# A change to a kernel

A Trainium2 kernel in raw Bass. Each change is traced through the code before it is run; then its result is given, and at the end why.

## The inputs

From the reference program:

~~~python
kernel_name = 'mk_flamingo_gated_d2_seqx_r4_b286a4'
~~~

The reference program's inputs, by name, type and shape:

~~~text
x: float32 [4, 1024, 256]
ctx_1024: float32 [4, 77, 256]
mask_BxS_ff1: float32 [4, 1024]
mask_BxS2_ik0: int32 [4, 77]
g_xattn: float32 [2]
g_ffn: float32 [2]
L0_xattn_Ws: float32 [256, 256]
L0_xattn_W: float32 [256, 256]
L0_xattn_w: float32 [256, 1]
L0_xattn_b: float32 [1, 256]
L0_xattn_Wcw: float32 [1, 256]
L0_xattn_bcw: float32 [1]
L0_xattn_Wcb: float32 [1, 256]
L0_xattn_bcb: float32 [1]
L0_ffn_W: float32 [256, 256]
L0_ffn_b: float32 [256]
L0_ffn_lora_down: float32 [4, 100]
L0_ffn_lora_up: float32 [50, 4]
L0_ffn_down_aux: float32 [100, 256]
L0_ffn_up_aux: float32 [256, 50]
L1_xattn_Wq: float32 [256, 256]
L1_xattn_bq: float32 [256]
L1_xattn_Wk: float32 [256, 256]
L1_xattn_bk: float32 [256]
L1_xattn_Wv: float32 [256, 256]
L1_xattn_bv: float32 [256]
L1_xattn_Wo: float32 [256, 256]
L1_xattn_bo: float32 [256]
L1_ffn_router_w: float32 [16, 256]
L1_ffn_bias: float32 [16]
L1_ffn_gate_w: float32 [16, 256, 256]
L1_ffn_up_w: float32 [16, 256, 256]
L1_ffn_down_w: float32 [16, 256, 256]
L1_ffn_sh_gate_w: float32 [256, 512]
L1_ffn_sh_up_w: float32 [256, 512]
L1_ffn_sh_down_w: float32 [512, 256]
~~~

## The kernel

This version passes the check below. Parts that the changes do not touch are left out, as marked.

~~~python
from contextlib import ExitStack
from dataclasses import dataclass
import numpy as np
import concourse.bass as bass
from concourse import mybir
F32 = mybir.dt.float32
F16 = mybir.dt.float16
I32 = mybir.dt.int32
ALU = mybir.AluOpType
ACT = mybir.ActivationFunctionType
AX = mybir.AxisListType.X
P = 128
D = 256
KC = D // P
B, S, TXT = 4, 1024, 77
TOK = 512
NT = TOK // P
STEPS = B * S // TOK
HALVES = S // TOK
HEADS, DH = 16, 16
HC = P // DH
PAIRS = HC * TXT
PH = PAIRS // 2
PCH = -(-PAIRS // P)
ROWS = [min(P, PAIRS - P * k) for k in range(PCH)]
GRP = -(-TXT // 4)
SL = 4 * GRP
E, NG, EPG, TOPG, TOPK = 16, 4, 4, 2, 4
EX = E + 2
NEG = -1e30
SCALE = 2.5
EPS = 1e-5
HRING = 3
SETS = 2 * GRP
SLOTS = 3 * EX
SOFT, FILM, KV, KVN, X1, LN2, LN2T, LIN, LN3, LN3T, QPROJ, PEAK, PEAKT, SCORES, PV, OT, WO, LN4, LN4T, ROUTE = (
    1, 5, 7, 5, 6, 7, 12, 13, 14, 18, 20, 22, 30, (31, 36), (35, 40), 42, 43, 45, 48, 50)
PEAK_SLOTS = [PEAK + u for u in range(NT * KC)]
SCORE_SLOTS = [first + k // 2 for first in SCORES for k in range(PCH)]
ROUTE_SLOTS = [ROUTE, ROUTE + 2, ROUTE + 3]
CHOOSE = 4
NORM1, NORM1T, FEAT, COPY = 0, 3, 5, 6
PRELUDE = [48, 49, 51, 52, 53]
PRELUDE0 = [42, 43, 45, 47, 53]
PHASES = [NORM1, NORM1 + 1, NORM1T, FEAT, COPY]
BUSY = (10, 12, 18, 20, 31, 32, 33, 36, 37, 42, 48)
BUSY1 = (2, 12, 22, 24, 26, 28, 29, 31, 32, 33, 37)
TANH_SLOTS, TANH_SLOTS1 = ([i for i in range(1, SLOTS - 2) if i not in busy][:SETS] for busy in (BUSY, BUSY1))
KV0 = 20
KV_AT = {0: 0, 1: 1, 2: 2, 7: 3}
AHEAD = [b for s, b in KV_AT.items() if b and s < 2 * b + 1]
class Tile:
    def __init__(self, t):
        self.t, self.half = t, t % HALVES
    def at(self, per, k):
        return self.t * per + k
    def batch_at(self, per, k):
        return self.t // HALVES * per + k
    def batch(self):
        return self.t // HALVES
TILES = [(0, 1), (2, 3), (4, 5), (6,), (7,)]
GROUPS = len(TILES)
PLACED = {ts[-1] + 2: g for g, ts in enumerate(TILES)}
CHUNKS = 2 * NT
BLOCKS_OF = [len(ts) * TOK * TOPK // P + E for ts in TILES]
PAIRS_OF = [n // 2 for n in BLOCKS_OF]
FIRST_R = [sum(PAIRS_OF[:g]) for g in range(GROUPS)]
REGION = [0, 1, 0, 1, 2]
BLOCKS = max(BLOCKS_OF)
REGION_ROWS = [P * max(n for n, at in zip(BLOCKS_OF, REGION) if at == r) for r in range(max(REGION) + 1)]
PIECE = 512
FILL_AT = (1, 2, 4)
WORDS = BLOCKS // 2
IN_XSCAN = len(TILES[0]) * NT
KEPT = STEPS - 2
PLACE = 4
XS = 47
SCATTER = 6
XGRING = 3
COMB = 5
LAST = STEPS + 3
FINAL = 12
SILU, PROD, HIGH, LOW, DOWN, ADD, KEEP, STORE = 1, 2, 3, 5, 8, 9, 10, 11
BEHIND = 2
A_LN2T, A_LN3T, A_OT, A_LN4T, A_Q, A_PEAKT, A_SC = 0, 0, 0, 0, 1, 0, 0
D_LN2T, D_LIN, D_LN3T, D_Q, D_QLO, D_PEAK, D_SC, D_PV, D_OT, D_WO, D_LN4T = 0, 1, 0, 1, 1, 0, 0, 0, 1, 1, 0
P_SC = 1
D_SOFT, A_EXP, D_EXP, A_FILM, D_FILM = 0, 0, 0, 0, 0
D_COPY = 0
ADD_LAG = 9
ROWS_RING = 6
COMB_AT = [(6 * SLOTS, 5), (8 * SLOTS, 5), (10 * SLOTS, 5), (11 * SLOTS, 3)]
def chunks(g):
    return [t * NT + j for t in TILES[g] for j in range(NT)]
def columns(g):
    return (0, CHUNKS) if len(TILES[g]) == 2 else (TILES[g][0] % 2 * NT, (TILES[g][0] % 2 + 1) * NT)
def last_unit(g):
    return OF_R[FIRST_R[g] + PAIRS_OF[g] - 1]
@dataclass
class Unit:
    n: int
    at: int
    routed: bool
    tile: int = 0
    e: int = 0
    f: int = 0
    g: int = 0
    pair: int = 0
    r: int = 0
    entries: tuple = ()
    y_ps: tuple = ()
    y_used: tuple = ()
    bank: int = 0
    stored: int = 0
    late: bool = False
    kept: int = 0
def plan():
    units = []
    nxt = [0] * GROUPS
    def routed(s, u, g):
        p = nxt[g]
        nxt[g] += 1
        units.append(Unit(len(units), s * SLOTS + 3 * u, True, g=g, pair=p, r=FIRST_R[g] + p))
    for s in range(2, LAST + 1):
        for u in range(6, 10):
            if s - 2 < STEPS:
                j = u - 6
                units.append(Unit(len(units), s * SLOTS + 3 * u, False, tile=s - 2, e=E + j // 2, f=j % 2))
        for u in range(18 if s > STEPS else 16):
            if 6 <= u < 10 and s - 2 < STEPS:
                continue
            left = [g for g in range(GROUPS) if nxt[g] < PAIRS_OF[g] and (s, u) >= (TILES[g][-1] + 2, 12)]
            if left:
                routed(s, u, left[0])
# ... lines 135 to 138 left out
    for n, v in enumerate(units):
# ... lines 140 to 142 left out
        elif v.f:
            v.entries = (entries,)
        entries += len(v.entries)
        v.bank = len(freed)
        v.late = v.routed and v.at >= LATE
        if v.routed or v.f:
# ... lines 149 to 167 left out
LATE = STEPS * SLOTS
UNITS, FREED = plan()
FIRST_LATE = min(v.n for v in UNITS if v.at >= LATE)
START = {v.at: v for v in UNITS}
OF_R = {v.r: v for v in UNITS if v.routed}
OF_S = {(v.tile, v.e, v.f): v for v in UNITS if not v.routed}
ENTRIES = [(v, b) for v in UNITS for b in range(len(v.entries))]
def began(T, lag):
    return START.get(T - lag)
def hid_free(v):
    return v.y_ps[1] if v.y_ps else UNITS[v.n + 1].y_ps[1]
def entry_free(n):
    v, b = ENTRIES[n]
    return v.y_ps[b] if v.routed else v.y_ps[1]
def rho_by(s, i):
    return s * SETS + len([at for at in tanh_slots(Tile(s)) if at + BEHIND <= i])
def scatter_slot(n, s):
    return SCATTER + (n // 4 * 3 if s < STEPS else n // 2)
def ups_by(T):
    return len([v for v in UNITS if v.at + 1 <= T])
def group_stored(g):
    return [max([v.stored for v in UNITS if v.routed and v.g <= g and 4 * v.late + v.n % 4 == n], default=0) for n in range(8)]
def tanh_slots(st):
    return TANH_SLOTS1 if st.t == 1 else TANH_SLOTS
def on_dve(last, st):
    return st.t <= last
def preludes(i, sc):
    if sc is None or sc.t == STEPS - 1:
        return []
    slots = PRELUDE if sc.t else PRELUDE0
    return [(phase, Tile(sc.t + 1)) for phase, at in zip(PHASES, slots) if at == i]
class Chain:
    def __init__(self, eng, sem):
        self.eng, self.sem, self.n = eng, sem, 0
    def link(self, ins):
        ins.then_inc(self.sem, 1)
        self.n += 1
        self.eng.wait_ge(self.sem, self.n)
def build(nc, a, out):
    ctx = ExitStack()
    with ctx:
        ctx.enter_context(nc.allow_non_contiguous_dma(reason="small vectors and matrices, once"))
        def sb(name, shape, dt=F32):
            return ctx.enter_context(nc.sbuf_tensor(name, shape, dt))
        def sem(name):
            return ctx.enter_context(nc.semaphore(name))
        gate_hi, gate_lo, up_hi, up_lo = (sb(n, [P, EX, KC, D], F16) for n in
                                          ("gate_hi", "gate_lo", "up_hi", "up_lo"))
        down_dram = nc.dram_tensor("down_split", [EX, P, 2 * KC * D], F16, kind="Internal").ap()
        xs_dram = [nc.dram_tensor(f"xs_rows{n}", [rows, 2 * D], F16, kind="Internal").ap() for n, rows in enumerate(REGION_ROWS)]
        y_dram = [nc.dram_tensor(f"y_rows{n}", [BLOCKS_OF[n] * P, D], F32, kind="Internal").ap() for n in range(GROUPS)]
        x_part = nc.dram_tensor("x_part", [STEPS, P, NT * D], F32, kind="Internal").ap()
        down = sb("down", [P, 4, 2, KC, D], F16)
        w_dram = nc.dram_tensor("w_split", [4, P, 2 * KC * D], F16, kind="Internal").ap()
# ... lines 222 to 271 left out
        before = sb("before", [P, P], F16)
# ... lines 273 to 325 left out
        kv_dram = [nc.dram_tensor(f"kv_rows{b}", [P, 2 * KC * (PAIRS + PCH * P)], F16, kind="Internal").ap() for b in AHEAD]
# ... lines 327 to 331 left out
        def store_rows(eng, v):
            rows = y_dram[v.g][v.pair * 2 * P:(v.pair + 1) * 2 * P, :].rearrange("(b p) d -> p b d", p=P)
            eng.dma_start(rows, y_rows(v).rearrange("p (b d) -> p b d", b=2)).then_inc(y_stored[4 * v.late + v.n % 4], 16)
        def y_rows(v):
            return y_late[v.n % 4] if v.late else y_out[v.n % 4]
        stage = [tile[:, n, :] for n in range(2)]
        stage += [down[:, n].rearrange("p a b c -> p (a b c)").bitcast(F32) for n in range(4)]
        stage += [xg[:, n].rearrange("p a b -> p (a b)").bitcast(F32) for n in range(2)]
        small_stage = [xs[:, h, 2 * n:2 * n + 2].rearrange("p t d -> p (t d)").bitcast(F32) for h in range(2) for n in range(2)]
        small_stage += [t[:, :, :].rearrange("p k t -> p (k t)").bitcast(F32) for t in (eT_hi, eT_lo)]
        RING = len(stage)
        wq_tmp, wo_tmp = (t[:, :, :].rearrange("p k t -> p (k t)").rearrange("p (h k d) -> p h k d", h=2, k=KC) for t in (qT_hi, qT_lo))
        psF = ctx.enter_context(nc.psum_tensor("psF", [P, 3, 512], F32))
        psE = ctx.enter_context(nc.psum_tensor("psE", [P, 3, 512], F32))
        psY = ctx.enter_context(nc.psum_tensor("psY", [P, 2, 512], F32))
        RHO = 2
        consts = sem("consts")
        x_loaded = [sem("x_loaded0"), sem("x_loaded1")]
        xscan_loaded = sem("xscan_loaded")
        part_stored = [sem("part_stored0"), sem("part_stored1")]
        xc_loaded = [sem("xc_loaded0"), sem("xc_loaded1")]
        xc_stored = [sem("xc_stored0"), sem("xc_stored1")]
        gathered, added, final_stored = sem("gathered"), sem("added"), sem("final_stored")
        rows_got = [sem(f"rows_got{n}") for n in range(ROWS_RING)]
        w_stored, w_lin_loaded, w_scan_loaded = sem("w_stored"), sem("w_lin_loaded"), sem("w_scan_loaded")
        xs_hi, xs_done = sem("xs_hi"), sem("xs_done")
        sel_ready, pos_ps, pos_read = sem("sel_ready"), sem("pos_ps"), sem("pos_read")
        slots_ready, ids_ready, scattered = sem("slots_ready"), sem("ids_ready"), sem("scattered")
        zero_filled = sem("zero_filled")
        xg_loaded = [sem(f"xg_loaded{n}") for n in range(XGRING)]
        y_stored = [sem(f"y_stored{n}") for n in range(8)]
        place_chain, add_chain = sem("place_chain"), sem("add_chain")
        ctx_loaded, text_loaded, wc_loaded, lora_loaded, rows_loaded = (
            sem(n) for n in ("ctx_loaded", "text_loaded", "wc_loaded", "lora_loaded", "rows_loaded"))
        small_loaded = [sem(f"small_loaded{n}") for n in range(6)]
        stage_loaded = [sem(f"stage_loaded{n}") for n in range(RING)]
        split_done = sem("split_done")
        down_stored = [sem(f"down_stored{n}") for n in range(4)]
        setup_pe, setup_dve, setup_act, setup_chain, pool_chain = (
            sem(n) for n in ("setup_pe", "setup_dve", "setup_act", "setup_chain", "pool_chain"))
        ctx8_ready, kv_ps, kv_hi, kv_lo, kv_chain = (
            sem(n) for n in ("ctx8_ready", "kv_ps", "kv_hi", "kv_lo", "kv_chain"))
        xn_scan, xT_scan, hi_scan, lo_scan = (sem(n) for n in ("xn_scan", "xT_scan", "hi_scan", "lo_scan"))
        feat_ready = sem("feat_ready")
        scan_chain = sem("scan_chain")
        xn_ready = sem("xn_ready")
        xT_ps = sem("xT_ps")
        hi_ready = sem("hi_ready")
        lo_ready = sem("lo_ready")
        feat_ps = sem("feat_ps")
        h_ready = sem("h_ready")
        rho_part = sem("rho_part")
        rhoT_ready, rho_ps = sem("rhoT_ready"), sem("rho_ps")
        sm_sub, sm_exp = sem("sm_sub"), sem("sm_exp")
        film_in, film_ready = sem("film_in"), sem("film_ready")
        lin_ps = sem("lin_ps")
# ... lines 388 to 401 left out
        def low_wait(eng, n):
            if n < FIRST_LATE:
                eng.wait_ge(glo_done, n + 1)
            else:
                eng.wait_ge(glo_late, n - FIRST_LATE + 1)
# ... lines 407 to 411 left out
        def w256(w):
            return w.rearrange("(k p) n -> p k n", p=P)
        def expert(e, what):
            if e < E:
                return w256(a[f"L1_ffn_{what}_w"][e])
            s = e - E
            if what == "down":
                return w256(a["L1_ffn_sh_down_w"][s * D:(s + 1) * D, :])
            return w256(a[f"L1_ffn_sh_{what}_w"][:, s * D:(s + 1) * D])
        staged = [(e, what) for e in range(EX) for what in ("gate", "up", "down")]
        def run(prelude, slot):
            if prelude:
                for phase in PHASES:
                    prelude(phase, Tile(0))
            for s in range(LAST + 1):
                for i in range(SLOTS):
                    slot(i, s, Tile(s) if s < STEPS else None, Tile(s - 1) if 0 < s <= STEPS else None)
            for i in range(FINAL):
                slot(i, LAST + 1, None, None)
        def place_due(i, s):
            return PLACED.get(s) if i == PLACE else None
        def chunk_due(i, s, lag):
            for g, (start, every) in enumerate(COMB_AT):
                late = s * SLOTS + i - start - lag(g)
                if late >= 0 and late % every == 0 and late // every < len(chunks(g)):
                    return g, late // every, chunks(g)[late // every]
            return None
        def gathers_before(n):
            return TOPK * ((n - IN_XSCAN) // ROWS_RING)
        def buffer(n):
            return (n - IN_XSCAN) % ROWS_RING
        def add_lag(g):
            return COMB - 2 if g == 0 else ADD_LAG
        def kv_stage(i, s):
            return (Tile(2 * KV_AT[s]), i - (KV if s else KV0)) if s in KV_AT else (None, 0)
        def kv_parts(kst, n):
            ahead = kst.batch() in AHEAD
            if n < 4:
                c, cut = n // 2, slice(n % 2 * PH, (n % 2 + 1) * PH)
                hi, lo = (K_ahead[:, 0], K_ahead[:, 1]) if ahead else (K_hi, K_lo)
                return lo[:, c, cut], hi[:, c, cut], kv32[:, n % 2, 0:PH]
            m, rows = n - 4, ROWS[n - 4]
            hi, lo = (V_ahead[0:rows, m, 0], V_ahead[0:rows, m, 1]) if ahead else (V_hi[0:rows, m, :, 0:P], V_lo[0:rows, m])
            return lo, hi, kv32[0:rows, n % 2, 0:D].rearrange("p (c d) -> p c d", c=KC)
        block = ctx.enter_context(nc.Block())
        @block.sync
        def _(sp):
            def load_x(st):
                if st.t >= 2:
                    sp.wait_ge(part_stored[st.half], st.batch_at(16, 0))
                sp.dma_start(x[:, st.half], xv[st.t]).then_inc(x_loaded[st.half], 16)
            def load_scan(st):
                if st.t:
                    sp.wait_ge(xn_scan, st.at(1, 0))
                if st.t == STEPS - 1:
                    sp.wait_ge(added, IN_XSCAN)
                sp.dma_start(xscan[:, :, :], xv[st.t]).then_inc(xscan_loaded, 16)
# ... lines 469 to 489 left out
            for dst, name in ((bq, "L1_xattn_bq"), (bk, "L1_xattn_bk")):
                sp.dma_start(dst[:, :], a[name].rearrange("(k p) -> p k", p=P)).then_inc(rows_loaded, 16)
            for dst, name in ((b1_row, "L0_ffn_b"), (bo_row, "L1_xattn_bo"), (bv_row, "L1_xattn_bv"), (rbias, "L1_ffn_bias")):
                sp.dma_start(dst[:, :], a[name].partition_broadcast(P)).then_inc(rows_loaded, 16)
            load_scan(Tile(1))
            sp.wait_ge(setup_pe, 2)
            load_x(Tile(0))
            load_x(Tile(1))
            for n in range(len(staged) + RING):
                if n >= RING:
                    sp.wait_ge(split_done, n - RING + 1)
                    e, what = staged[n - RING]
                    if what == "down":
                        sp.dma_start(down_dram[e], hid[:, e % 4].rearrange("p a t -> p (a t)")).then_inc(down_stored[e % 4], 16)
                if n == RING + 14:
                    sp.wait_ge(setup_dve, 6)
                    for m, src in enumerate((w_lin[:, :, :, :], wo_tmp, wq_tmp, w_scan[:, :, :, :])):
                        sp.dma_start(w_dram[m], src.rearrange("p h k d -> p (h k d)")).then_inc(w_stored, 16)
                if n < len(staged):
                    e, what = staged[n]
                    sp.dma_start(stage[n % RING].rearrange("p (k d) -> p k d", k=KC), expert(e, what)).then_inc(stage_loaded[n % RING], 16)
            for n in range(4):
                sp.wait_ge(down_stored[n], 16 * len(range(n, EX, 4)))
            sp.wait_ge(consts, 11)
            def zero_piece(n, m):
                zeros = peakT[2 * 32:P, :].unsqueeze(1)
                sp.dma_start(xs_dram[n][m * PIECE:(m + 1) * PIECE].rearrange("(n p) c -> p n c", p=P // 2),
                             zeros.to_broadcast([P // 2, PIECE // (P // 2), 2 * D])).then_inc(zero_filled, 16)
            def load_w(dst, m, loaded):
                sp.dma_start(dst[:, :, :, :].rearrange("p h k d -> p (h k d)"), w_dram[m]).then_inc(loaded, 16)
            def slot(i, s, sc, st):
                T = s * SLOTS + i
                if st and i == 2:
                    if st.t == 0:
                        sp.wait_ge(w_stored, 64)
                    sp.wait_ge(feat_ps, min(s + 1, STEPS))
                    load_w(w_scan, 2, w_scan_loaded)
                    if st.t:
                        sp.wait_ge(wo_ps, st.at(2, 0))
                        load_w(w_lin, 0, w_lin_loaded)
                if st and i == 18:
                    sp.wait_ge(lin_ps, st.at(2, 2))
                    load_w(w_lin, 1, w_lin_loaded)
                if st and i == 26 and s <= STEPS - 2:
                    sp.wait_ge(q_ps, st.at(2, 2))
                    load_w(w_scan, 3, w_scan_loaded)
                if s in KV_AT and KV_AT[s] in AHEAD and i == 14:
                    b = KV_AT[s]
                    n = AHEAD.index(b)
                    sp.wait_ge(kv_lo, 9 * (b + 1))
                    sp.dma_start(k_rows[n], K_ahead).then_inc(kv_saved, 16)
                    sp.dma_start(v_rows[n][:, 0:PCH - 1], V_ahead[:, 0:PCH - 1]).then_inc(kv_saved, 16)
                    sp.dma_start(v_rows[n][0:ROWS[-1], PCH - 1], V_ahead[0:ROWS[-1], PCH - 1]).then_inc(kv_saved, 16)
                if s % 2 == 0 and s // 2 in AHEAD and i == 45:
                    n, rows = AHEAD.index(s // 2), ROWS[-1]
# ... lines 545 to 552 left out
                if v and v.routed:
                    if v.r == 0:
                        sp.wait_ge(kv_saved, 48 * len(AHEAD))
                    if v.pair == 0:
                        sp.wait_ge(scattered, 16 * NT * TOPK * (TILES[v.g][-1] + 1))
                    if v.r >= XGRING:
                        sp.wait_ge(up_ps, OF_R[v.r - XGRING].n + 1)
                    sp.dma_start_transpose(xg[:, v.r % XGRING], xs_dram[REGION[v.g]][v.pair * 2 * P:(v.pair + 1) * 2 * P, :]).then_inc(
                        xg_loaded[v.r % XGRING], 16)
                v = began(T, 3)
                if v and v.entries:
# ... lines 564 to 567 left out
                    for b, n in enumerate(v.entries):
                        if n == 0:
                            sp.wait_ge(kv_saved, 48 * len(AHEAD))
                        if n >= 4:
                            sp.wait_ge(y_ps, entry_free(n - 4))
# ... lines 573 to 580 left out
                if v and v.routed and not v.late:
                    sp.wait_ge(y_used, v.y_used[0])
                    store_rows(sp, v)
                if s in FILL_AT and i % 4 == 0 and i // 4 * PIECE < REGION_ROWS[FILL_AT.index(s)]:
                    zero_piece(FILL_AT.index(s), i // 4)
                if sc and 1 <= sc.t < STEPS - 1 and i == (44 if sc.t == STEPS - 2 else 3):
                    load_scan(Tile(s + 1))
# ... lines 588 to 602 left out
            def store_chunk(n):
                sp.wait_ge(added, n + 1)
                t, j = n // NT, n % NT
                if t < KEPT:
                    sp.dma_start(ov[t][:, j], xc[:, n % 2]).then_inc(xc_stored[n % 2], 16)
                else:
                    sp.dma_start(ov[t][:, j], x[:, t % 2, j]).then_inc(final_stored, 16)
# ... lines 610 to 616 left out
        def _(pool):
# ... lines 618 to 642 left out
            pool.affine_select(out=lower[:, :, :], in_=lower[:, :, :], compare_op=ALU.is_ge, fill=0.0,
                               base=-1, pattern=[[1, E], [-1, E]], channel_multiplier=0).then_inc(consts, 1)
            last = pool.tensor_copy(V_hi[:, :, :, P:P + HC], pair_mask[:, :, :].unsqueeze(2).to_broadcast([P, PCH, KC, HC]))
            last.then_inc(consts, 1)
            pool.memset(peak[:, :, :], 0.0).then_inc(consts, 1)
# ... lines 648 to 653 left out
            def gather(n, g):
                c = n % CHUNKS
                if n >= IN_XSCAN + ROWS_RING:
                    pool.wait_ge(added, n - ROWS_RING + 1)
                dst = rows_ring[buffer(n)] if g else xscan
                for k in range(TOPK):
                    pool.indirect_dma_start(dst[:, k], None, y_dram[g],
                                            bass.IndirectOffsetOnAxis(ap=slot_i[:, g % 3, c, k:k + 1], axis=0)).then_inc(
                        rows_got[buffer(n)] if g else gathered, 16)
            def keep_pace(i, s):
                if s < STEPS:
                    pool.wait_ge(rho_part, rho_by(s, i - 1))
                elif s <= LAST:
                    pool.wait_ge(up_ps, ups_by(s * SLOTS + i - 3))
            def slot(i, s, sc, st):
                T = s * SLOTS + i
                if 2 <= s < STEPS + 2 and i == 0:
                    ex = Tile(s - 2)
                    low = lower[:, :, :].unsqueeze(1).to_broadcast([P, NT, E, E])
                    pool.wait_ge(compared, ex.at(1, 1))
                    rk.link(pool.tensor_tensor(rank_b, rank_b, low, ALU.mult))
                    pool.tensor_tensor(rank_a, rank_a, rank_b, ALU.add).then_inc(ranked, 1)
                v = began(T, LOW)
                if v and v.n < FIRST_LATE:
                    n = v.n % 4
                    pool.wait_ge(ghi_done, v.n + 1)
                    pool.tensor_tensor(hid_lo[:, n], tile[:, v.n % 2], hid_hi[:, n], ALU.subtract).then_inc(glo_done, 1)
                if st and i == XS:
                    mine = xs[:, st.half]
                    pool.wait_ge(xn_ready, st.at(3, 3))
                    if st.t >= 2:
                        pool.wait_ge(scattered, 16 * NT * TOPK * (next(ts for ts in TILES if st.t - 2 in ts)[-1] + 1))
                    pool.tensor_copy(mine[:, :, 0:D], xn[:, :, :]).then_inc(xs_hi, 1)
                    pool.wait_ge(xs_hi, st.at(1, 1))
                    pool.tensor_tensor(mine[:, :, D:2 * D], xn[:, :, :], mine[:, :, 0:D], ALU.subtract).then_inc(xs_done, 1)
                g = PLACED.get(s)
                if g is not None and i >= SCATTER:
                    lo, hi = columns(g)
                    if i == SCATTER:
                        pool.wait_ge(xs_done, TILES[g][-1] + 1)
                        pool.wait_ge(slots_ready, g + 1)
                        held = [h for h in range(g) if REGION[h] == REGION[g]]
                        if not held:
                            pool.wait_ge(zero_filled, 16 * sum(REGION_ROWS[:REGION[g] + 1]) // PIECE)
                        else:
                            for v in [OF_R[last_unit(held[-1]).r - m] for m in range(XGRING)]:
                                pool.wait_ge(xg_loaded[v.r % XGRING], 16 * (v.r // XGRING + 1))
                    mine = [n for n in range((hi - lo) * TOPK) if scatter_slot(n, s) == i]
                    if mine:
                        keep_pace(i, s)
                    for n in mine:
                        c, k = lo + n // TOPK, n % TOPK
                        pool.indirect_dma_start(xs_dram[REGION[g]], bass.IndirectOffsetOnAxis(ap=slot_i[:, g % 3, c, k:k + 1], axis=0),
                                                xs[:, c // NT, c % NT], None).then_inc(scattered, 16)
                due = chunk_due(i, s, lambda g: 0)
                if due:
                    g, at, n = due
                    if at == 0:
                        for m, count in enumerate(group_stored(g)):
                            if count:
                                pool.wait_ge(y_stored[m], count)
                        if g == 0:
                            pool.wait_ge(xn_scan, s + 1)
                        else:
                            pool.wait_ge(rho_part, STEPS * SETS)
                    if g == 0 and n:
                        pool.wait_ge(added, n)
                    keep_pace(i, s)
                    gather(n, g)
                kst, k0 = kv_stage(i, s)
                if kst and 0 <= k0 < KVN:
# ... lines 725 to 741 left out
        def _(pe):
            def product(out_, terms):
                for n, (lh, ll, rh, rl) in enumerate(terms):
                    pe.matmul(out_, lh, rh, start=n == 0, stop=False)
                    pe.matmul(out_, lh, rl, start=False, stop=False)
                    last = pe.matmul(out_, ll, rh, start=False, stop=n == len(terms) - 1)
                return last
            def turn(out_, in_, rows=P):
                return pe.transpose(out_, in_, ident[0:rows, 0:rows])
# ... lines 751 to 756 left out
            def setup(part):
# ... lines 758 to 765 left out
                if part == 1:
                    pe.wait_ge(wc_loaded, 80)
                    for n in range(2):
                        for k in range(KC):
                            last = pe.matmul(psE[:, n, 0:B * TXT], wc_cols[:, n, k:k + 1].to_broadcast([P, P]), ctxT[:, k, :],
                                             start=k == 0, stop=k == KC - 1)
                    last.then_inc(setup_pe, 1)
# ... lines 773 to 794 left out
            def routed_product(out_, w_hi, w_lo, e, f, v, b):
                mine = slice(b * P, (b + 1) * P)
                n = v.r % XGRING
                return product(out_, [(w_hi[:, bass.ds(e, 1), k, f * P:(f + 1) * P].rearrange("p o d -> p (o d)"),
                                       w_lo[:, bass.ds(e, 1), k, f * P:(f + 1) * P].rearrange("p o d -> p (o d)"),
                                       xg[:, n, k, mine], xg[:, n, KC + k, mine]) for k in range(KC)])
            def gate_up(v, bank, w_hi, w_lo):
                if v.routed:
                    for b in range(2):
                        for f in range(2):
                            cols = slice((2 * b + f) * P, (2 * b + f + 1) * P)
                            last = routed_product(psE[:, bank, cols], w_hi, w_lo, owners[v.n][b], f, v, b)
                    return last
                return product(psE[:, bank], [(w_hi[:, v.e, k, v.f * P:(v.f + 1) * P], w_lo[:, v.e, k, v.f * P:(v.f + 1) * P],
                                               eT_hi[:, k], eT_lo[:, k]) for k in range(KC)])
            def addresses(v):
                if v.pair == 0:
                    pe.wait_ge(ids_ready, v.g + 1)
                word = pe.value_load(ids[0:1, v.g % 3, v.pair:v.pair + 1])
                owners[v.n] = [pe.snap((word >> (4 * b)) & 15, min_val=0, max_val=E - 1) for b in range(2)]
                for e in owners[v.n]:
                    for c in range(2 * KC):
                        pe.lower_val((e * (KC * D) + c * P) * 2)
            def gate(v):
                if v.n == 0:
                    pe.wait_ge(split_done, len(staged))
                if v.n >= 2:
                    pe.wait_ge(g_done, v.n - 1)
                if v.routed:
                    pe.wait_ge(xg_loaded[v.r % XGRING], 16 * (v.r // XGRING + 1))
                else:
                    pe.wait_ge(lo_ready, Tile(v.tile).at(8, 8))
                gate_up(v, 2 * v.n % 3, gate_hi, gate_lo).then_inc(gate_ps, 1)
            def up(v):
                if v.n >= 1:
                    pe.wait_ge(silu_done, v.n)
                gate_up(v, (2 * v.n + 1) % 3, up_hi, up_lo).then_inc(up_ps, 1)
                owners.pop(v.n, None)
# ... lines 833 to 856 left out
            def positions(g):
                lo, hi = columns(g)
                chosen = sel[:, lo:hi, :].rearrange("p c e -> p (c e)")
                width = (hi - lo) * E
                pe.matmul(psF[:, 1, 0:width], before[:, :], chosen, start=True, stop=False)
                for c in range(1, hi - lo):
                    pe.matmul(psF[:, 1, c * E:width], ones[:, :], chosen[:, 0:width - c * E], start=False, stop=c == hi - lo - 1)
                for c in range(lo, hi):
                    last = pe.matmul(psF[:, 1, width:width + E], ones[:, :], sel[:, c], start=c == lo, stop=c == hi - 1)
                return last
            def transpose_x(done):
                for c in range(KC):
                    for t in range(NT):
                        last = turn(psF[:, c, t * P:(t + 1) * P], xn[:, t, c * P:(c + 1) * P])
                    last.then_inc(done, 1)
            def rho_set(st, g, c):
                js = range(min(4, TXT - 4 * g))
                pe.wait_ge(h_ready, st.at(2 * TXT, 8 * g + (c + 1) * len(js)))
                for j in js:
                    last = pe.matmul(psF[32 * j:32 * j + 32, RHO, :], wslide[:, c, 31 - g:63 - g],
                                     tanh_tiles[:, st.at(SETS, 2 * g + c) % HRING, j],
                                     start=g == 0 and c == 0, stop=c == 1 and 4 * (g + 1) + j >= TXT)
                last.then_inc(rho_part, 1)
# ... lines 880 to 901 left out
            def scan(i, st):
                for s in range(SETS):
                    if i == tanh_slots(st)[s] + BEHIND:
                        if s == 0:
                            if st.t == 0:
                                pe.wait_ge(consts, 2)
                            else:
                                pe.wait_ge(rhoT_ready, st.at(1, 0))
                        rho_set(st, s // 2, s % 2)
            def slot(i, s, sc, st):
                T = s * SLOTS + i
# ... lines 913 to 928 left out
                if g is not None:
                    pe.wait_ge(sel_ready, TILES[g][-1] + 1)
                    positions(g).then_inc(pos_ps, 1)
                for phase, nx in preludes(i, sc):
# ... lines 933 to 936 left out
                if kst and 0 <= k0 < KVN:
                    if k0 == 0:
                        pe.wait_ge(ctx8_ready, kst.batch_at(1, 1))
                        if s:
                            pe.wait_ge(sm_sub, st.at(1, 1))
                            placed = len([at for at in PLACED if at <= s])
                            if placed:
                                pe.wait_ge(pos_read, placed)
# ... lines 945 to 1074 left out
        def _(act):
            def high_half(dst, ready, per, n, st, done, last=0):
                if on_dve(last, st):
                    return
                for c in range(KC):
                    act.wait_ge(ready, st.at(per, 2 * n + c + 1))
                    act.copy(dst[:, c], psF[:, c]).then_inc(done, 1)
            def prelude(j, st):
                if j == NORM1T:
                    high_half(xT_hi, xT_scan, 2, 0, st, hi_scan, last=2)
# ... lines 1085 to 1101 left out
            def slot(i, s, sc, st):
                T = s * SLOTS + i
# ... lines 1104 to 1106 left out
                if v:
# ... lines 1108 to 1115 left out
                    else:
                        act.wait_ge(down_stored[n], 16 * len(range(n, EX, 4)))
                    act.copy(hid_hi[:, n], tile[:, v.n % 2]).then_inc(ghi_done, 1)
                v = began(T, SILU)
                if v:
# ... lines 1121 to 1123 left out
                    else:
                        act.wait_ge(split_done, len(staged))
                    act.activation(tile[:, v.n % 2], psE[:, 2 * v.n % 3], ACT.Silu).then_inc(silu_done, 1)
                v = began(T, STORE)
# ... lines 1128 to 1181 left out
        def _(dve):
# ... lines 1183 to 1189 left out
            def split(ch, hi, lo, src):
                ch.link(dve.tensor_copy(hi, src))
                return dve.tensor_tensor(lo, src, hi, ALU.subtract)
# ... lines 1193 to 1195 left out
            def by_slot(dst, src, op):
                whole = TXT // 4
                d = dst.rearrange("p (j i) -> p i j", j=4)
                op(d[:, 0:whole, :], src[:, 0:4 * whole].rearrange("p (i j) -> p i j", j=4))
                su.link(op(d[:, whole, 0:TXT - 4 * whole], src[:, 4 * whole:TXT]))
# ... lines 1201 to 1247 left out
            def split_expert(n):
                e, what = staged[n]
                dve.wait_ge(stage_loaded[n % RING], 16 * (n // RING + 1))
                if what == "down":
                    if e >= 4:
                        dve.wait_ge(down_stored[e % 4], 16 * (e // 4))
                    hi, lo, src = hid_hi[:, e % 4], hid_lo[:, e % 4], stage[n % RING]
                else:
                    hi, lo = (gate_hi, gate_lo) if what == "gate" else (up_hi, up_lo)
                    hi, lo, src = hi[:, e], lo[:, e], stage[n % RING].rearrange("p (k d) -> p k d", k=KC)
                split(su, hi, lo, src).then_inc(split_done, 1)
            def moments(ch, src, norm):
                for t in range(NT):
                    last = dve.bn_stats(stats[:, t, :], src[:, t, :])
                ch.link(last)
                for t in range(NT):
                    last = dve.bn_aggr(norm[:, :, t], stats[:, t, :])
                ch.link(last)
# ... lines 1266 to 1284 left out
            def normalise(ch, src, norm, done):
                inverse_root(ch, norm[:, 1])
                for t in range(NT):
                    last = dve.tensor_scalar(xn[:, t, :], src[:, t, :], norm[:, 0, t:t + 1], norm[:, 1, t:t + 1],
                                             ALU.subtract, ALU.mult)
                last.then_inc(done, 1)
            def low_half(hi, lo, ready, per, n, st, done, turned=xT_ps, last=0):
                for c in range(KC):
                    if on_dve(last, st):
                        dve.wait_ge(turned, st.at(per, 2 * n + c + 1))
                        dve.tensor_copy(hi[:, c], psF[:, c]).then_inc(ready, 1)
                    dve.wait_ge(ready, st.at(per, 2 * n + c + 1))
                    dve.tensor_tensor(lo[:, c], psF[:, c], hi[:, c], ALU.subtract).then_inc(done, 1)
            def compare(v, n, a_, b_):
                mine = v.unsqueeze(3).to_broadcast([P, NT, n, n])
                theirs = v.unsqueeze(2).to_broadcast([P, NT, n, n])
                dve.tensor_tensor(a_, theirs, mine, ALU.is_gt)
                return dve.tensor_tensor(b_, theirs, mine, ALU.is_equal)
            def break_ties(ch, n, b_):
                low = lower[:, 0:n, 0:n].unsqueeze(1).to_broadcast([P, NT, n, n])
                ch.link(dve.tensor_tensor(b_, b_, low, ALU.mult))
            def count(ch, dst, a_, b_):
                ch.link(dve.tensor_tensor(a_, a_, b_, ALU.add))
                ch.link(dve.tensor_reduce(dst, a_, AX, ALU.add))
            def route(part, st):
                score, biased = rs[:, 1], rs[:, 2]
                by = biased.rearrange("p t (g n) -> p t g n", g=NG)
                if part == 0:
                    dve.wait_ge(score_ready, st.at(1, 1))
                    fr.link(dve.tensor_scalar(score, rs[:, 0], 0.5, 0.5, ALU.mult, ALU.add))
                    fr.link(dve.tensor_tensor(biased, score, rbias[:, :].unsqueeze(1).to_broadcast([P, NT, E]), ALU.add))
                    group_scores(by)
                if part == 1:
                    mask_groups(by)
                if part == 2:
                    compare(rs[:, 6], E, rank_a, rank_b).then_inc(compared, 1)
            def group_scores(by):
                q4 = [rs[:, 3, :, 4 * n:4 * n + 4] for n in range(4)]
                dve.tensor_tensor(q4[0], by[:, :, :, 0], by[:, :, :, 1], ALU.max)
                dve.tensor_tensor(q4[1], by[:, :, :, 0], by[:, :, :, 1], ALU.min)
                dve.tensor_tensor(q4[2], by[:, :, :, 2], by[:, :, :, 3], ALU.max)
                fr.link(dve.tensor_tensor(q4[3], by[:, :, :, 2], by[:, :, :, 3], ALU.min))
                top, mid, rest_, second = [rs[:, 4, :, 4 * n:4 * n + 4] for n in range(4)]
                dve.tensor_tensor(top, q4[0], q4[2], ALU.max)
                dve.tensor_tensor(mid, q4[0], q4[2], ALU.min)
                fr.link(dve.tensor_tensor(rest_, q4[1], q4[3], ALU.max))
                fr.link(dve.tensor_tensor(second, mid, rest_, ALU.max))
                fr.link(dve.tensor_tensor(rs[:, 5, :, 0:4], top, second, ALU.add))
            def mask_groups(by):
                gscore, grank, chosen, off = [rs[:, 5, :, 4 * n:4 * n + 4] for n in range(4)]
                a4, b4 = (work[:, n:n + NT * NG * NG].rearrange("p (t e f) -> p t e f", t=NT, e=NG) for n in (0, 1024))
                fr.link(compare(gscore, NG, a4, b4))
                break_ties(fr, NG, b4)
                count(fr, grank, a4, b4)
                fr.link(dve.tensor_scalar(chosen, grank, float(TOPG), None, ALU.is_lt))
                fr.link(dve.tensor_scalar(off, chosen, 1.0, None, ALU.subtract))
                masked = rs[:, 6].rearrange("p t (g n) -> p t g n", g=NG)
                fr.link(dve.tensor_tensor(masked, by, chosen.unsqueeze(3).to_broadcast([P, NT, NG, EPG]), ALU.mult))
                fr.link(dve.tensor_tensor(masked, masked, off.unsqueeze(3).to_broadcast([P, NT, NG, EPG]), ALU.add))
            def choose(st):
                score = rs[:, 1]
# ... lines 1346 to 1354 left out
                rc.link(dve.tensor_scalar(scale, scale, SCALE, gains[:, 3:4], ALU.mult, ALU.mult))
                rc.link(dve.tensor_tensor(gw[:, mine], rs[:, 9], scale.unsqueeze(2).to_broadcast([P, NT, E]), ALU.mult))
            def place(g):
                lo, hi = columns(g)
                cols, blocks = (hi - lo) * E, BLOCKS_OF[g]
                mine, wide = slice(lo, hi), hi - lo
                dve.wait_ge(pos_ps, g + 1)
                dve.wait_ge(xs_done, TILES[g][-1] + 1)
                pl.link(dve.tensor_scalar(share, psF[:, 1, cols:cols + E], 1.0 / P, None, ALU.mult))
                pl.link(dve.tensor_tensor(over, share.unsqueeze(2).to_broadcast([P, E, 8]),
                                          iota[:, 0:8].unsqueeze(1).to_broadcast([P, E, 8]), ALU.is_gt))
                pl.link(dve.tensor_reduce(nblk, over, AX, ALU.add))
                pl.link(dve.tensor_tensor(lows, lower[:, :, :], nblk.unsqueeze(1).to_broadcast([P, E, E]), ALU.mult))
                pl.link(dve.tensor_reduce(first, lows, AX, ALU.add))
                pl.link(dve.tensor_tensor(past, first, nblk, ALU.add))
                dve.scalar_tensor_tensor(out=dest[:, mine], in0=first.unsqueeze(1).to_broadcast([P, wide, E]), scalar=float(P),
                                         in1=psF[:, 1, 0:cols].rearrange("p (c e) -> p c e", c=wide),
                                         op0=ALU.mult, op1=ALU.add).then_inc(pos_read, 1)
                pl.link(dve.tensor_tensor(fill[:, 0:blocks], iota[0:1, 0:blocks].unsqueeze(2).to_broadcast([1, blocks, E]),
                                          past[0:1].unsqueeze(1).to_broadcast([1, blocks, E]), ALU.is_ge))
                pl.link(dve.tensor_reduce(owner[:, 0:blocks], fill[:, 0:blocks], AX, ALU.add))
                pl.link(dve.tensor_scalar(owner[:, 0:blocks], owner[:, 0:blocks], float(E - 1), None, ALU.min))
# ... lines 1377 to 1395 left out
            def add_shared(v, b):
                dve.wait_ge(y_ps, v.y_ps[b])
                if v.e > E:
                    dve.wait_ge(y_used, OF_S[v.tile, E, 1].y_used[b])
                xt = x[:, v.tile % 2, 2 * b:2 * b + 2].rearrange("p t d -> p (t d)")
                dve.scalar_tensor_tensor(out=xt, in0=psY[:, (v.bank + b) % 2], scalar=sh_scale[:, 0:1], in1=xt,
                                         op0=ALU.mult, op1=ALU.add).then_inc(y_used, 1)
            def keep_rows(v):
                dve.wait_ge(y_ps, v.y_ps[1])
                dve.tensor_copy(y_out[v.n % 4], psY[:, v.bank % 2]).then_inc(y_used, 1)
            def add_rows(dst, rows, g, c):
                for k in range(TOPK):
                    last = dve.scalar_tensor_tensor(out=dst, in0=rows[:, k], scalar=wk[:, g % 3, c, k:k + 1], in1=dst,
                                                    op0=ALU.mult, op1=ALU.add)
                    if k < TOPK - 1:
                        ad.link(last)
                return last
# ... lines 1413 to 1446 left out
            def scan(i, st):
                if st.t == 0:
                    if i in (0, 3, 6, 10):
                        setup((0, 3, 6, 10).index(i) + 2)
                    for n in range(len(staged) * i // (SLOTS - 3), min(len(staged) * (i + 1) // (SLOTS - 3), len(staged))):
                        split_expert(n)
            def slot(i, s, sc, st):
                T = s * SLOTS + i
# ... lines 1455 to 1492 left out
                if kst and k0 == -2:
                    t0 = kst.batch() * TXT
                    for dst, src in ((ctx8_hi, ctxT_hi), (ctx8_lo, ctxT_lo)):
                        for k2 in range(KC):
                            s = src[:, k2, bass.ds(t0, TXT)].unsqueeze(1).to_broadcast([P, HC, TXT])
                            last = dve.tensor_copy(dst[:, k2], s)
                    last.then_inc(ctx8_ready, 1)
                if kst and 0 <= k0 < KVN:
                    for n in range(2 * k0, min(2 * (k0 + 1), 9)):
# ... lines 1502 to 1509 left out
                        if n < 4:
                            c, hf = n // 2, n % 2
                            mask = head_mask[:, HC // 2 * hf:HC // 2 * (hf + 1)].unsqueeze(2).to_broadcast([P, HC // 2, TXT])
                            kv.link(dve.scalar_tensor_tensor(out=tmp.rearrange("p (h t) -> p h t", t=TXT),
                                                             in0=psF[:, n % 2, 0:PH].rearrange("p (h t) -> p h t", t=TXT),
                                                             scalar=bk[:, c:c + 1], in1=mask, op0=ALU.add, op1=ALU.mult))
                        else:
                            m, rows = n - 4, ROWS[n - 4]
                            kv.link(dve.tensor_tensor(kv32[0:rows, n % 2, 0:D], psF[0:rows, n % 2, 0:D], bv_row[0:rows, :],
                                                      ALU.add))
                            mask = V_hi[0:rows, m, :, P:P + HC].unsqueeze(3).to_broadcast([rows, KC, HC, DH])
                            kv.link(dve.tensor_tensor(tmp.rearrange("p c (h d) -> p c h d", h=HC),
                                                      tmp.rearrange("p c (h d) -> p c h d", h=HC), mask, ALU.mult))
# ... lines 1523 to 1527 left out
                if i == SOFT + D_SOFT:
                    dve.wait_ge(rho_ps, st.at(1, 1))
                    rho = psF[:, 0].rearrange("p (t j i) -> p t j i", t=NT, j=4)[:, :, :, 0:GRP]
                    mask = text_mask[:, bass.ds(b, 1), :].rearrange("p b (j i) -> p b j i", j=4).to_broadcast([P, NT, 4, GRP])
                    fr.link(dve.tensor_tensor(sm[:, 0].rearrange("p t (j i) -> p t j i", j=4), rho, mask, ALU.add))
                    fr.link(dve.tensor_reduce(smax[:, :], sm[:, 0], AX, ALU.max))
                    dve.tensor_tensor(sm[:, 1], sm[:, 0], smax[:, :].unsqueeze(2).to_broadcast([P, NT, SL]),
                                      ALU.subtract).then_inc(sm_sub, 1)
                if i == SOFT + 1 + D_EXP:
# ... lines 1537 to 1627 left out
INPUTS = ["x", "ctx_1024", "mask_BxS2_ik0", "g_xattn", "g_ffn",
# ... lines 1629 to 1634 left out
def kernel(**inputs):
# ... lines 1636 to 1639 left out
    for name in INPUTS:
        v = np.ascontiguousarray(inputs[name])
        arrays[f"in_{name}"] = v
        args[name] = nc.dram_tensor(f"in_{name}", v.shape, mybir.dt.from_np(v.dtype), kind="ExternalInput").ap()
    out = nc.dram_tensor("out_x", (B, S, D), F32, kind="ExternalOutput").ap()
# ... lines 1645 to 1648 left out
~~~

## The check

Each version is built for the chip and then run in the instruction-level simulator with its race detector on. The run must end, and the outputs must be finite and agree with the reference within bounds. A version can fail by a data race, a semaphore race, a deadlock, NaN or inf, wrong values, a read of memory that it has not written, or a refusal by the build. The simulator fills memory that was never written with NaN and refuses most reads of bytes that still belong to an earlier tile. The race detector takes semaphore waits and drains, with what follows from them, as order. Queue order serves between TensorE's matmuls and transposes, except in the row-tile case below; on another engine it does not order a compute instruction's write after an earlier compute instruction's read, whatever the distance. It also counts as data races, when nothing orders them, two engines on one PSUM bank and 32-partition quadrant, reads included; two matmuls from different row tiles of one tiling mode into one bank and quadrant; and two Pool instructions in which different Q7 cores both read or both write the same 16 partitions, the cores being counted from each operand's start partition. A wait on an engine's compute instruction covers its earlier compute instructions. Most reads of SBUF or PSUM bytes last written under another tensor's name are refused, padding included.

## Change 1, to the kernel above

~~~diff
--- before.py
+++ after.py
@@ -58,18 +58,18 @@
         return self.t // HALVES * per + k
     def batch(self):
         return self.t // HALVES
-TILES = [(0, 1), (2, 3), (4, 5), (6,), (7,)]
+TILES = [(0,), (1, 2), (3, 4), (5, 6), (7,)]
 GROUPS = len(TILES)
 PLACED = {ts[-1] + 2: g for g, ts in enumerate(TILES)}
 CHUNKS = 2 * NT
 BLOCKS_OF = [len(ts) * TOK * TOPK // P + E for ts in TILES]
 PAIRS_OF = [n // 2 for n in BLOCKS_OF]
 FIRST_R = [sum(PAIRS_OF[:g]) for g in range(GROUPS)]
-REGION = [0, 1, 0, 1, 2]
+REGION = [0, 1, 0, 1, 0]
 BLOCKS = max(BLOCKS_OF)
 REGION_ROWS = [P * max(n for n, at in zip(BLOCKS_OF, REGION) if at == r) for r in range(max(REGION) + 1)]
 PIECE = 512
-FILL_AT = (1, 2, 4)
+FILL_AT = (1, 2)
 WORDS = BLOCKS // 2
 IN_XSCAN = len(TILES[0]) * NT
 KEPT = STEPS - 2
@@ -89,7 +89,7 @@
 D_COPY = 0
 ADD_LAG = 9
 ROWS_RING = 6
-COMB_AT = [(6 * SLOTS, 5), (8 * SLOTS, 5), (10 * SLOTS, 5), (11 * SLOTS, 3)]
+COMB_AT = [(6 * SLOTS, 5), (8 * SLOTS, 5), (9 * SLOTS + 16, 4), (10 * SLOTS + 30, 3)]
 def chunks(g):
     return [t * NT + j for t in TILES[g] for j in range(NT)]
 def columns(g):
~~~

### Trace

1. The hunks.
 - `TILES` regroups to (0,), (1,2), (3,4), (5,6), (7,). This alters PLACED, BLOCKS_OF, PAIRS_OF, FIRST_R, IN_XSCAN, `plan()`, and the waits on scattered, pos_read and ids_ready.
 - `REGION` becomes [0,1,0,1,0]: two xs_rows DRAM tensors.
 - `FILL_AT` becomes (1,2): zero_filled increments.
 - `COMB_AT` moves groups 2 and 3: gathers, adds, rows_ring, y_stored.

2. Sizes. BLOCKS_OF = 32,48,48,48,32 and PAIRS_OF = 16,24,24,24,16, total 104, formerly also 104. BLOCKS stays 48, WORDS 24. PLACED = {2:0, 4:1, 6:2, 8:3, 9:4}. IN_XSCAN = 4. No visible SBUF shape grows.

3. Does a pair of odd then even tile break the columns? For (1,2), `columns` gives (0,8). xs[c//NT] puts tile 2 in c=0..3 and tile 1 in c=4..7. `gather` uses `c = n % CHUNKS`: n=4..7 for tile 1, n=8..11 giving 0..3 for tile 2. Scatter and gather agree.

4. xs reuse: tile 3 overwrites half 1 at s=4, slot 47, waiting for scattered of tile 1's group, 16\*16\*3. Those scatters sit at s=4, slots 6 to 27. Tile 7 at s=8 waits for 16\*16\*7, with scatters at slots 6 to 21. Both waits are fed earlier in Pool's own order.

5. sel reuse: tile 3 chooses at s=5; `place(1)` on DVE waits `pos_ps` 2 at s=4, so the matmul reads are finished. gw follows the same dates.

6. Units by hand. Group 0 runs s=2 u=12..15 (4) and s=3 (12). Group 1 has 4 at s=4, 12 at s=5, 8 at s=6, ending u=11. Group 2 starts at (6,12) and ends at (8,11). Group 3 has 4 at s=8, 14 at s=9, 6 at s=10, ending u=5. Group 4 takes 12 at s=10 and 4 at s=11.

7. Does the earlier r=0 meet K_ahead? sp has `if v.r == 0: sp.wait_ge(kv_saved, 48 * len(AHEAD))`, wanting 96. The b=2 stores issue at s=2, i=14; r=0 starts at slot 36. The transpose lead is unprinted, but XGRING is 3 and group scatters formerly ended at slot 27 for the same start slot. The wait is behind the stores unless the lead exceeds 22 slots.

8. s=2 now has both place and KV in psF bank 1. PE at k0=0 has `placed = len([at for at in PLACED if at <= s])`, here 1, and waits pos_read 1 before slot 7's matmul. DVE raises pos_read with the last PSUM read in place. Closed; old s=7 had this pairing. Aliases of place's scratch are in unprinted lines.

9. Region reuse. Group 2 waits for group 0's last three transposes; group 4 has held=[0,2] and waits for group 2's. Each transpose r waits up_ps of r-3, whose gate waited xg_loaded, so three waits cover all. Group 2 ends at s=8, group 4 scatters at s=9. Leftover rows are finite and not gathered.

10. Fills: 6144/512 = 12 pieces each, at i=0..44 of s=1 and s=2. Group 0 waits 192 at s=2, slot 6, while region 1's pieces add to the same semaphore. Can these meet 192 early? The DMA page of the Trainium skill warns that later DMAs can fill a shared count. The former code also waited 192 with the s=2 pieces unordered against it, so the shape is old, though closer in time. The last s=1 piece has ten slots in hand. This stays a risk.

11. Combine slots. g0: 324 to 339; g1: 432 to 467; g2: 502 to 530; g3: 570 to 591. No overlap, so `chunk_due` drops none. Stores: g2's last unit 465+11=476 before 502; g3's 555+11=566 before 570.

12. Rings. buffer(4)=0. A gather waits `added` n-5; at step 3 and lag 9, chunk k-6 is added at 3k-9, earlier. Pool's `added` wait at s=6, slot 5 is met by DVE at slot 3. `load_scan(Tile(7))` waits added 4, at slot 44 after the last add at slot 18.

13. slot_i, wk and ids index g%3: group 3 reuses 0 at s=8 after group 0's adds at s=6; group 4 reuses 1 at s=9 after group 1's last add at 476. Group 3 mixes tile 5 (xc) and tile 6 (x); `store_chunk` decides by t. add_chunk is left out.

14. Weighing: nothing printed breaks. The riskiest access is the first xg transpose at s=2, closed by the kv_saved and scattered waits; the zero_filled count is the residual doubt. A pass is forecast.

Verdict before the run: it passes the check (chance of passing: 75 in 100).

### Result

The version failed with a semaphore race.

~~~text
SemaphoreRace: Pool (I-3025) waits for semaphore $130 zero_filled >= 192, which can be met by SP (I-242) (incremented it to 128), SP (I-243) (incremented it to 144), SP (I-244) (incremented it to 160), SP (I-245) (incremented it to 176), SP (I-246) (incremented it to 192) and also by SP (I-246) (incremented it to 192), SP (I-247) (incremented it to 208), SP (I-254) (incremented it to 224), SP (I-255) (incremented it to 240), SP (I-256) (incremented it to 256): on hardware the wait may pass after either.
~~~

## Trying a fix

Step 10 found this: Pool's `zero_filled >= 192` counts region 0's twelve pieces, through I-246, but SP's I-247 and I-254 to I-256 are region 1's, reaching 208 to 256. One semaphore per region supplies exact totals; the SP and Pool lines must both index it.

~~~diff
--- before.py
+++ after.py
@@ -358,5 +358,5 @@
         sel_ready, pos_ps, pos_read = sem("sel_ready"), sem("pos_ps"), sem("pos_read")
         slots_ready, ids_ready, scattered = sem("slots_ready"), sem("ids_ready"), sem("scattered")
-        zero_filled = sem("zero_filled")
+        zero_filled = [sem(f"zero_filled{n}") for n in range(len(REGION_ROWS))]
         xg_loaded = [sem(f"xg_loaded{n}") for n in range(XGRING)]
         y_stored = [sem(f"y_stored{n}") for n in range(8)]
@@ -515,5 +515,5 @@
                 zeros = peakT[2 * 32:P, :].unsqueeze(1)
                 sp.dma_start(xs_dram[n][m * PIECE:(m + 1) * PIECE].rearrange("(n p) c -> p n c", p=P // 2),
-                             zeros.to_broadcast([P // 2, PIECE // (P // 2), 2 * D])).then_inc(zero_filled, 16)
+                             zeros.to_broadcast([P // 2, PIECE // (P // 2), 2 * D])).then_inc(zero_filled[n], 16)
             def load_w(dst, m, loaded):
                 sp.dma_start(dst[:, :, :, :].rearrange("p h k d -> p (h k d)"), w_dram[m]).then_inc(loaded, 16)
@@ -695,5 +695,5 @@
                         held = [h for h in range(g) if REGION[h] == REGION[g]]
                         if not held:
-                            pool.wait_ge(zero_filled, 16 * sum(REGION_ROWS[:REGION[g] + 1]) // PIECE)
+                            pool.wait_ge(zero_filled[REGION[g]], 16 * REGION_ROWS[REGION[g]] // PIECE)
                         else:
                             for v in [OF_R[last_unit(held[-1]).r - m] for m in range(XGRING)]:
~~~

Each region has 6144 / 512 = 12 pieces, so each semaphore ends at exactly 192 and each wait needs every increment it will ever get; no other piece can stand in. Groups 0 and 1 wait on their own region, and groups 2 to 4 follow through `held`. One more semaphore is taken, which likely fits. The larger doubt is a second fault from the new grouping, in left-out lines or place's scratch at s=2, that the first one hid. Chance of passing: 72 in 100.

The patched version deadlocked.

~~~text
DeadlockException: Deadlock detected!
simulate(): machine quiescent with 5 timeline(s) still parked — deadlock:
  Core 0: SP waits for an instruction of its own.
  Core 0: SP is stuck at I-2720 (DMACopy, kernel.py:599): xc_stored0 (Sem108) is 160 and must be >= 176. SP I-2722 (DMACopy, kernel.py:607) would add 16, but comes 1 instruction after this wait, on the same engine; 1 more instruction would add to it.
  Core 0: PL is stuck at I-4289 (EventSemaphore, just before kernel.py:660): y_stored4 (Sem139) is 160 and must be >= 192. ACT I-30866 (DMACopy, kernel.py:334) would add 16, but comes 13 instructions after I-30846, where ACT is stuck; 1 more instruction would add to it.
[cut]
~~~

### A second try, on top of the first

The first fault is gone: the wait on `zero_filled` now passes, and a deadlock shows that it hid. SP stops at `xc_stored0 >= 176`, eleven stores, while the eleventh, I-2722 of chunk 20, lies behind that wait. This is likely chunk 22's left-out load into `xc[:, n % 2]`. Change 1's `(10 * SLOTS + 30, 3)` sets it off: formerly the spacing 3 served only tile 6, stored from `x` as `t < KEPT` fails; now group 3 includes tile 5, chunks 20 to 23. Two chunks on gives 6 slots; group 2's chunks, two of them 8 slots apart, passed. Pool waits for group 4's last stores, likely held up behind SP. The message is cut. A repair must put chunk 20's store first: spacing 4, keeping the new start and grouping.

~~~diff
--- before.py
+++ after.py
@@ -90,5 +90,5 @@
 ADD_LAG = 9
 ROWS_RING = 6
-COMB_AT = [(6 * SLOTS, 5), (8 * SLOTS, 5), (9 * SLOTS + 16, 4), (10 * SLOTS + 30, 3)]
+COMB_AT = [(6 * SLOTS, 5), (8 * SLOTS, 5), (9 * SLOTS + 16, 4), (10 * SLOTS + 30, 4)]
 def chunks(g):
     return [t * NT + j for t in TILES[g] for j in range(NT)]
~~~

Chunk 20's store now comes two slots earlier against chunk 22's load, the spacing that group 2 ran through with the same buffers. Group 3's gathers fall at 570 to 598 and its last add at 607, before the old schedule's last add at 612, so the tail keeps its room. Groups 2 and 3 do not overlap. The doubt is a later fault among group 4's left-out gathers and stores, or in the cut part of the message. Chance of passing: 77 in 100.

The patched version passed the check.

The run confirms the two patches together; spacing 4 was not run without the semaphore split, and no chip ran it. Both cure their faults without adding waits. Given up are one more semaphore and change 1's spacing of 3 for group 3. That chunk 22's load waits there was a guess at left-out lines. "The old schedule's last add at 612" is group 3's: `COMB_AT` holds four groups, and tile 7 comes outside it.

## Why change 1 failed

The first rule comes from the message and the DMA page of the Trainium skill: a wait on a count is sound only if increments that it does not count cannot stand in for those it does. They cannot when they are ordered after the wait, or after the counted increments. Before the change, group 0's wait came at s=3, a step later; no printed line shows what ordered it.

The second rule comes from the deadlock: an engine must not wait for a count that only its own later instruction can bring. Before the change tiles 4 and 5, the last to pass through `xc`, had spacing 5, which left 10 slots between chunks that share a buffer.

A chip can be harmed by the first fault: the page says that later DMAs' early engine completions can fill a shared count. A late zero could then overwrite scattered rows. No such corruption was run.

The trace in hindsight. Step 10 reached the place and asked the right question: "Can these meet 192 early?" It cited the shared-count warning, then left the doubt unsettled with "the shape is old, though closer in time". It assumed that the old pass covered the new wait. No printed line bears out its claim that the old s=2 pieces were "unordered against it". Slots in hand are not order, and no printed wait holds region 1's first pieces back until Pool has passed 192; SP's `scattered` wait before the first transpose holds back only what SP issues after it.

Its ten slots, 54 - 44, reach from the last s=1 piece to the first region 1 piece at s=2, i=0; to Pool's wait at i=6 there are 16. Step 14 then opened with "nothing printed breaks" and called the count a residual doubt, although step 10 had left it open.

The second fault went unnamed. Step 12 tested spacing 3 against `rows_ring`, with six buffers, but not against `xc`, with two. Step 13 saw that tile 5 goes through `xc` and did not set this beside the new spacing.

To carry over. When a change moves a wait on a DMA semaphore into the span where later DMAs post to the same semaphore, check that no increment which the wait does not count can stand in for one that it counts; one that is ordered after the wait, or after the increments that it counts, cannot. An older pass with the wait elsewhere does not answer that. When it also moves work to a tighter spacing that formerly served only work outside a ring, check the spacing against every ring that the moved work passes through.
